# A change to a kernel

A Trainium2 kernel in raw Bass. Each change is traced through the code before it is run; then its result is given, and at the end why.

## The inputs

The reference program's inputs, by name, type and shape:

~~~text
x: float32 [8, 256, 256]
ctx_768: float32 [8, 120, 192]
L0_xattn_W_proj: float32 [192, 256]
L0_xattn_b_proj: float32 [256]
L0_xattn_g_state: float32 [256]
L0_xattn_beta_state: float32 [256]
L0_xattn_g_input: float32 [256]
L0_xattn_beta_input: float32 [256]
L0_xattn_g_out: float32 [256]
L0_xattn_beta_out: float32 [256]
L0_xattn_W_u: float32 [512, 256]
L0_xattn_b_u: float32 [256]
L0_xattn_W_r: float32 [512, 256]
L0_xattn_b_r: float32 [256]
L0_xattn_W_n: float32 [512, 256]
L0_xattn_b_n: float32 [256]
L1_xattn_ln1_g: float32 [256]
L1_xattn_ln1_b: float32 [256]
L1_xattn_a1_Wq: float32 [256, 1024]
L1_xattn_a1_Wk: float32 [256, 1024]
L1_xattn_a1_Wv: float32 [256, 1024]
L1_xattn_a1_Wo: float32 [1024, 256]
L1_xattn_a1_bo: float32 [256]
L1_xattn_ln2_g: float32 [256]
L1_xattn_ln2_b: float32 [256]
L1_xattn_a2_Wq: float32 [256, 1024]
L1_xattn_a2_Wk: float32 [192, 1024]
L1_xattn_a2_Wv: float32 [192, 1024]
L1_xattn_a2_Wo: float32 [1024, 256]
L1_xattn_a2_bo: float32 [256]
L1_xattn_ln3_g: float32 [256]
L1_xattn_ln3_b: float32 [256]
L1_xattn_ff_Wp: float32 [256, 2048]
L1_xattn_ff_bp: float32 [2048]
L1_xattn_ff_Wo: float32 [1024, 256]
L1_xattn_ff_bo: float32 [256]
~~~

## The kernel

This version passes the check below. Parts that the changes do not touch are left out, as marked.

~~~python
from collections import namedtuple
from contextlib import ExitStack
import concourse.bass as bass
from concourse import mybir
F32 = mybir.dt.float32
F32R = mybir.dt.float32r
ALU = mybir.AluOpType
ACT = mybir.ActivationFunctionType
AX = mybir.AxisListType
B, S, D = 8, 256, 256
SC, DC = 120, 192
HEADS, DH = 16, 64
PAIRS = HEADS // 2
FF = 1024
KT = D // 128
NT = S // 128
EPS = 1e-5
L0B = 2
L0T = L0B * NT
# ... lines 20 to 22 left out
VW = 3 * DH
# ... lines 24 to 33 left out
KTILES = {"L0_xattn_W_proj": 2, "L0_xattn_W_r": 4, "L0_xattn_W_u": 4, "L0_xattn_W_n": 4,
          "L1_xattn_a1_Wq": 2, "L1_xattn_a1_Wk": 2, "L1_xattn_a1_Wv": 2, "L1_xattn_a1_Wo": PAIRS,
          "L1_xattn_a2_Wq": 2, "L1_xattn_a2_Wk": 2, "L1_xattn_a2_Wv": 2, "L1_xattn_a2_Wo": PAIRS,
          "L1_xattn_ff_Wp": 2, "L1_xattn_ff_Wo": FF // 128}
NCOL = {w: D if w.startswith("L0") or w.endswith("Wo") else 2 * FF if w.endswith("Wp") else HEADS * DH for w in KTILES}
# ... lines 39 to 65 left out
Phase = namedtuple("Phase", "n cols gamma beta bias wo")
A1 = Phase(1, S, "L1_xattn_ln1_g", "L1_xattn_ln1_b", "L1_xattn_a1_bo", "L1_xattn_a1_Wo")
A2 = Phase(2, SC, "L1_xattn_ln2_g", "L1_xattn_ln2_b", "L1_xattn_a2_bo", "L1_xattn_a2_Wo")
FFN = Phase(3, 0, "L1_xattn_ln3_g", "L1_xattn_ln3_b", "L1_xattn_ff_bo", "L1_xattn_ff_Wo")
STEPS = 2 * B * PAIRS
def phase_of(b):
    return (A1, A2, FFN)[b // B]
def products_until(b, g):
    if b < B:
        return PAIRS * b + g + 1
    return PAIRS * B + 6 * (b - B) + (2, 2, 3, 3, 5, 5, 6, 6)[g]
def key_product(b, c):
    return PAIRS * B + 6 * (b - B) + (1, 4)[c]
def query_product(b, c):
    return PAIRS * B + 6 * (b - B) + (2, 3, 5, 6)[c]
# ... lines 81 to 86 left out
def build(nc, x, ctx_p, weights, params, rows, ident_in, x1_dram, x2_dram, x3_dram, out):
    es = ExitStack()
    with es:
        def sb(name, shape, dt=F32, where=es):
            return where.enter_context(nc.sbuf_tensor(name, shape, dt))
# ... lines 92 to 98 left out
        ident = sb("ident", [128, 128])
# ... lines 100 to 109 left out
        ones = sb("ones", [128, S])
# ... lines 111 to 157 left out
            keep = sb("l0_keep", [128, KT, L0T * 128], where=l0)
            cand = sb("l0_cand", [128, KT, L0T * 128], where=l0)
            x1o = sb("l0_out", [128, L0T, D], where=l0)
        with ExitStack() as l1:
            xin = sb("x_in", [128, NT, D], where=l1)
            xhat = sb("xhat", [128, NT, D], where=l1)
            hf = xhat
            xb = sb("x_plus_bias", [128, 2, NT, D], where=l1)
            hh = sb("hT_hi", [128, 2, KT, S], F32R, where=l1)
            hl = sb("hT_lo", [128, 2, KT, S], F32R, where=l1)
            xo = sb("x_out", [128, NT, D], where=l1)
            with ExitStack() as att:
                qkh = sb("qkT_hi", [128, PAIRS, 2, S], F32R, where=att)
                qkl = sb("qkT_lo", [128, PAIRS, 2, S], F32R, where=att)
                vh = sb("v_hi", [128, NT, PAIRS * VW], F32R, where=att)
                vl = sb("v_lo", [128, NT, PAIRS * VW], F32R, where=att)
                p = sb("p", [128, 2, 2, NT * S], where=att)
                pTh = sb("pT_hi", [128, 2, 2, NT * S], F32R, where=att)
                pTl = sb("pT_lo", [128, 2, 2, NT * S], F32R, where=att)
# ... lines 177 to 184 stand in the diff
                cin = sb("ctx_in", [SC, D], where=att)
                ch = sb("cT_hi", [128, KT, SC], F32R, where=att)
                cl = sb("cT_lo", [128, SC], F32R, where=att)
            kdh = qkh[:, :, 1, 0:2 * SC]
            kdl = qkl[:, :, 1, 0:2 * SC]
            gl = p[:, 0, 0, :].rearrange("p (a n) -> p a n", a=2)
            fu = p[:, 0, 1, :].rearrange("p (a n) -> p a n", a=2)
            fh = qkh[:, :, 0, :]
            fl = qkl[:, :, 0, :]
        bank = [es.enter_context(nc.psum_tensor(f"bank{i}", [128, 512], F32)) for i in range(8)]
        consts_in = sem("consts_in")
        passed = sem("passed")
        neg_half_ready = sem("neg_half_ready")
        half_b_ready = sem("half_b_ready")
        zeros_ready = sem("zeros_ready")
        staged = [sem(f"weights_staged{i}") for i in range(STAGES)]
        w_hi_ready = sem("w_hi_ready")
        w_ready = sem("w_ready")
        z = {n: sem("l0_" + n) for n in (
            "x_in0", "x_in1", "c_in0", "c_in1", "rows_in", "xT", "cT", "xT_full", "xT_hi", "xT_split", "cT_hi", "cT_split", "stats",
            "rstd", "xhat", "tokT", "tok", "tokT_hi", "tokT_split", "tok_full", "tok_hi", "tok_split", "scores",
            "negmax", "exp", "pT", "pT_hi", "pT_split", "routed", "rstats", "rrstd", "rhat", "psT", "ps_full",
            "ps_hi", "ps_split", "inT", "in_full", "in_hi", "in_split", "gate_r", "tanh_r", "rps", "rps_hi",
            "rps_split", "gate_u", "tanh_u", "kept", "gate_n", "cand", "new_step", "new", "new_tok", "ostats", "orstd",
            "ohat", "scaled", "out", "stored")}
# ... lines 210 to 218 stand in the diff
        def load_weights(sp, first, last):
            for n in range(first, last):
                if n >= STAGES:
                    sp.wait_ge(w_ready, n - STAGES + 1)
                for c, col, width, at, twice in UNITS[n].src:
                    dst, src, done = stage[:, n % STAGES, at:at + width], weights[c][:, col:col + width], staged[n % STAGES]
                    if twice:
                        sp.dma_start(dst[0:RC, :], src[0:RC, :]).then_inc(done, 16)
                        sp.dma_start(dst[RC:2 * RC, :], src[0:RC, :]).then_inc(done, 16)
                    else:
                        sp.dma_start(dst, src).then_inc(done, 16)
        def unit_of(buf, n):
            u = UNITS[n]
            part = buf[:, u.at:u.at + u.width].rearrange("p (a n) -> p a n", a=2)
            return part[:, :, u.half * HALF:(u.half + 1) * HALF]
        def weights_hi(act, n):
            act.wait_ge(staged[n % STAGES], staged_until(n))
            src, dst = stage[:, n % STAGES, :].rearrange("p (a n) -> p a n", a=2), unit_of(WH, n)
            if UNITS[n].scaled:
                nc.scalar.mul(dst, src, DH ** -0.5).then_inc(w_hi_ready, 1)
            else:
                nc.scalar.copy(dst, src).then_inc(w_hi_ready, 1)
        def weights_lo(dve, n):
# ... lines 242 to 244 left out
            if UNITS[n].scaled:
                nc.vector.scalar_tensor_tensor(out=dst, in0=src, scalar=DH ** -0.5, in1=hi,
                                               op0=ALU.mult, op1=ALU.subtract).then_inc(w_ready, 1)
# ... lines 248 to 266 left out
        def k_src(b, c, e):
            return k_bank(b, c)[e * DH:(e + 1) * DH, 0:4 * SC].rearrange("p (g n) -> p g n", g=4)
        def k_dst(buf, c, e):
            return buf[e * DH:(e + 1) * DH, 4 * c:4 * c + 4, e * SC:(e + 1) * SC]
# ... lines 271 to 276 left out
        def score_bank(G, e):
            return bank[(2 * G + e) % 3 if G < STEPS // 2 else G % 3]
        def scores_at(G, e, t):
            if G < STEPS // 2:
                return score_bank(G, e)[:, t * S:(t + 1) * S]
            return score_bank(G, e)[:, t * S + e * SC:t * S + (e + 1) * SC]
        def cols_of(G):
            return S if G < STEPS // 2 else SC
# ... lines 285 to 288 left out
        def _(sp):
            for a in (z, y):
                sp.sem_inc(a["stored"], 16)
            def batches(dram, first, n):
                return dram[bass.ds(first, n), :, :].rearrange("b (t p) d -> p (b t) d", p=128)
            def load_x(it):
                if it >= 2:
                    sp.wait_ge(z["xT"], it - 1)
                    sp.wait_ge(z["xhat"], it - 1)
                sp.dma_start(x0[:, it % 2, :, :], batches(x, it * L0B, L0B)).then_inc(z[f"x_in{it % 2}"], 16)
            def load_c(it):
                if it >= 2:
                    sp.wait_ge(z["cT"], it - 1)
                csrc = ctx_p[bass.ds(it * L0B, L0B), :, :].rearrange("b s d -> s b d")
                sp.dma_start(c0[:, it % 2, :, 0:DC], csrc[:, :, 0:DC]).then_inc(z[f"c_in{it % 2}"], 16)
                sp.dma_start(c0[:, it % 2, :, DC:D], csrc[:, :, 128:DC]).then_inc(z[f"c_in{it % 2}"], 16)
            def store_first(it):
                sp.wait_ge(z["out"], it + 1)
                sp.dma_start(batches(x1_dram, it * L0B, L0B), x1o[:, :, :]).then_inc(z["stored"], 16)
            load_c(0)
            sp.dma_start(ident[:, :], ident_in).then_inc(consts_in, 16)
            load_x(0)
            sp.dma_start(pp[:, :], params).then_inc(consts_in, 16)
            load_weights(sp, 0, 1)
            for i in range(len(ROWS)):
                sp.dma_start(row(ROWS[i]), rows[i:i + 1, :].partition_broadcast(128)).then_inc(z["rows_in"], 16)
            load_weights(sp, 1, STAGES)
            load_x(1)
            load_c(1)
            load_weights(sp, STAGES, 12 - STAGES)
# ... lines 319 to 322 left out
            load_weights(sp, 12 - STAGES, 12)
            for it in range(NI):
                store_first(it)
            sp.wait_ge(z["stored"], 16 * (NI + 1))
            source = (x1_dram, x2_dram, x3_dram)
            result = (x2_dram, x3_dram, out)
            def load(b):
                if b >= 1:
                    sp.wait_ge(y["xb"], b)
                    sp.wait_ge(y["xhat"], b * NT)
                if b >= B:
                    sp.wait_ge(y["stored"], 16 * (b - B + 2))
                sp.dma_start(xin[:, :, :], batches(source[b // B], b % B, 1)).then_inc(y["in"], 16)
            def load_context(b):
                if b > B:
                    sp.wait_ge(y["cT"], b - B)
                csrc = ctx_p[bass.ds(b - B, 1), :, :].rearrange("b s d -> (b s) d")
                sp.dma_start(cin[:, 0:DC], csrc[:, 0:DC]).then_inc(y["c_in"], 16)
                sp.dma_start(cin[:, DC:D], csrc[:, 128:DC]).then_inc(y["c_in"], 16)
# ... lines 342 to 365 stand in the diff
            nc.gpsimd.memset(neg_half[:, :], -0.5).then_inc(neg_half_ready, 1)
            pool.wait_ge(neg_half_ready, 1)
            def scale_and_shift(inv, var, shift, nm, stats, done, it):
                pool.wait_ge(stats, it + 1)
                nc.gpsimd.tensor_tensor(inv[:, :], var[:, :], neg_half[:, :], ALU.pow).then_inc(done, 1)
                pool.wait_ge(done, 2 * it + 1)
                nc.gpsimd.tensor_tensor(shift[:, :], nm[:, :], inv[:, :], ALU.mult).then_inc(done, 1)
            def state_scale(it):
                scale_and_shift(rstdx, vx, nmrx, negmx, z["stats"], z["rstd"], it)
            def full_xT(it):
                pool.wait_ge(z["xT_split"], it + 1)
                if it >= 2:
                    pool.wait_ge(z["kept"], it - 1)
                nc.gpsimd.tensor_tensor(xTf[:, it % 2, :, :], xTh[:, :, :].bitcast(F32), xTl[:, :, :].bitcast(F32),
                                        ALU.add).then_inc(z["xT_full"], 1)
            def gain_out(it):
                pool.wait_ge(z["ohat"], it + 1)
                if it == 0:
                    pool.wait_ge(z["rows_in"], 16 * len(ROWS))
                nc.gpsimd.tensor_tensor(x1o[:, :, :], x1o[:, :, :],
                                        row("L0_xattn_g_out").unsqueeze(1).broadcast_to([128, L0T, D]),
                                        ALU.mult).then_inc(z["scaled"], 1)
                pool.wait_ge(z["scaled"], it + 1)
                nc.gpsimd.tensor_tensor(x1o[:, :, :], x1o[:, :, :],
                                        row("L0_xattn_beta_out").unsqueeze(1).broadcast_to([128, L0T, D]),
# ... lines 391 to 404 left out
                if it >= 1:
                    gain_out(it - 1)
            state_scale(0)
            full_xT(0)
            routed_scale(0)
            for it in range(NI):
                first_layer(it)
            out_scale(NI - 1)
            gain_out(NI - 1)
            nc.gpsimd.memset(ones[:, :], 1.0).then_inc(neg_half_ready, 1)
            pool.wait_ge(neg_half_ready, 2)
            def inverse_std(b):
                pool.wait_ge(y["stats"], (b + 1) * 3 * NT)
                nc.gpsimd.tensor_tensor(rstd[:, 0:NT], mv[:, 0:NT, 1], neg_half[:, 0:NT], ALU.pow
                                        ).then_inc(y["rstd"], 1)
            def add_bias(b):
                pool.wait_ge(y["in"], (b + 1) * 16)
                if b >= 2:
                    pool.wait_ge(y["out"], b - 1)
# ... lines 424 to 435 stand in the diff
                pool.wait_ge(y["o_hi"], G + 1)
                nc.gpsimd.tensor_tensor(ol[:, G % PAIRS, :], of[:, :], oh[:, G % PAIRS, :].bitcast(F32),
# ... lines 438 to 444 stand in the diff
                    add_bias(b + 1)
                if G >= 1:
                    split_o(G - 1)
            inverse_std(0)
            add_bias(0)
            for G in range(STEPS):
                step(G)
            for b in range(2 * B, 3 * B):
                if b == 2 * B:
                    split_o(STEPS - 1)
                if b + 1 < 3 * B:
                    inverse_std(b + 1)
                    add_bias(b + 1)
        @block.scalar
        def _(act):
            act.wait_ge(consts_in, 16 * 2)
            iu = KT * PCOLS.index("L0_xattn_b_u")
            nc.scalar.mul(half_b[:, :], pp[:, iu:iu + 2 * KT], 0.5).then_inc(half_b_ready, 1)
            act.wait_ge(half_b_ready, 1)
            def hi_xT(it):
# ... lines 465 to 467 left out
                for kt in range(KT):
                    nc.scalar.copy(xTh[:, kt, :], bank[(5, 0)[kt]][:, :]).then_inc(z["xT_hi"], 1)
            def hi_context(it):
                act.wait_ge(z["cT"], it + 1)
                nc.scalar.copy(cTh[:, :, :], first_c()).then_inc(z["cT_hi"], 1)
# ... lines 473 to 478 left out
            def hi_tokens(it):
                act.wait_ge(z["tok_full"], it + 1)
                nc.scalar.copy(tkh[:, :, :], tkf[:, :, :]).then_inc(z["tok_hi"], 1)
# ... lines 482 to 487 left out
            def hi_pT(it):
                act.wait_ge(z["pT"], it + 1)
                nc.scalar.copy(pTh0[:, :], bank[2][0:SC, :]).then_inc(z["pT_hi"], 1)
            def state_gains(it):
# ... lines 492 to 496 left out
                for kt in range(KT):
                    act.wait_ge(z["ps_full"], KT * it + kt + 1)
                    nc.scalar.copy(psh[:, kt, :], psf[:, kt, :]).then_inc(z["ps_hi"], 1)
            def routed_gains(it):
# ... lines 501 to 505 left out
                for kt in range(KT):
                    act.wait_ge(z["in_full"], KT * it + kt + 1)
                    nc.scalar.copy(inh[:, kt, :], inf[:, kt, :]).then_inc(z["in_hi"], 1)
# ... lines 509 to 583 left out
            normalise_out(NI - 1)
            def prepare(b):
                act.wait_ge(y["h_full"], (b + 1) * KT)
                nc.scalar.copy(hh[:, b % 2, :, :], hf[:, :, :]).then_inc(y["h_hi"], 1)
            def round_context(b):
                act.wait_ge(y["cT"], b - B + 1)
                nc.scalar.copy(ch[:, :, :], c_src()).then_inc(y["cT_hi"], 1)
            def softmax_pair(G):
                cols = cols_of(G)
                for e in range(2):
                    act.wait_ge(y["negmax"], 2 * G + e + 1)
                    for t in range(NT):
                        last = nc.scalar.activation(p[:, G % 2, e, t * cols:(t + 1) * cols],
                                                    scores_at(G, e, t), ACT.Exp,
                                                    bias=negmax[:, G % 2, t, e:e + 1],
                                                    accum_out=expsum[:, G % 2, t, e:e + 1])
                    last.then_inc(y["exp"], 1)
            def round_pT(G):
                r, n = (128, NT * S) if cols_of(G) == S else (SC, S)
# ... lines 603 to 611 stand in the diff
            def round_keys(b, c):
                act.wait_ge(y["qk"], key_product(b, c))
                for e in range(2):
                    last = nc.scalar.copy(k_dst(kdh, c, e), k_src(b, c, e))
                last.then_inc(y["qk_hi"], 1)
            def round_queries(b, c):
                act.wait_ge(y["qk"], query_product(b, c))
                nc.scalar.copy(qkh[:, 2 * c:2 * c + 2, 0, :], q_src(b, c)).then_inc(y["qk_hi"], 1)
            def round_values(b, c):
                act.wait_ge(y["v"], value_product(b, c))
                nc.scalar.copy(v_dst(vh, b, c), v_src(b, c)).then_inc(y["v_hi"], 1)
            def step_self(G):
                b, i = divmod(G, PAIRS)
                turn = b == B - 1
                if i == 4:
                    round_values(b, 1)
                if i == 5:
                    round_values(b, 3)
                if i == 6:
                    if turn:
                        round_queries(B, 0)
                    else:
                        round_values(b + 1, 0)
                if i == 7:
                    round_values(b + 1, 0 if turn else 2)
                round_pT(G)
                softmax_pair(G + 1)
                if i == 3:
                    prepare(b + 1)
                if i <= 4:
                    round_self(b, i + 3)
                elif not turn:
                    round_self(b + 1, i - 5)
                elif i == 5:
                    round_keys(B, 0)
                elif i == 6:
                    round_queries(B, 1)
                if b == 0 and i in (0, 2, 4):
                    weights_hi(act, 9 + i // 2)
                if turn and i <= 2:
# ... lines 652 to 659 stand in the diff
                if i == 4 and more:
                    round_context(b + 1)
                if i == 5 and more:
                    round_keys(b + 1, 0)
                if i == 6 and more:
                    round_values(b + 1, 0)
                round_pT(G)
                if G + 1 < STEPS:
                    softmax_pair(G + 1)
                if i == 3:
                    prepare(b + 1)
                if i == 0:
                    round_keys(b, 1)
                if i in (1, 2):
                    round_queries(b, i + 1)
                if i == 3:
                    round_values(b, 1)
                if i in (5, 6) and more:
                    round_queries(b + 1, i - 5)
                if b == B and i in (3, 4):
                    act.wait_ge(y["wo"], B)
# ... lines 681 to 687 stand in the diff
                    act.wait_ge(y["up"], it * 8 + j + 1)
                    if 8 * it + j >= 2:
                        act.wait_ge(y["glu"], it * 8 + j - 1)
                    nc.scalar.activation(gl[:, j % 2, :], bank[j % 4][:, S:2 * S], ACT.Gelu,
                                         bias=pp[:, NPC - 8 + j:NPC - 7 + j]).then_inc(y["gelu"], 1)
# ... lines 693 to 699 stand in the diff
                    prepare(b + 1)
            def round_f(it, j):
                act.wait_ge(y["glu"], it * 8 + j + 1)
                if it >= 1:
                    act.wait_ge(y["down"], 8 * (it - 1) + j + 1)
                nc.scalar.copy(fh[:, j, :], fu[:, j % 2, :]).then_inc(y["f_hi"], 1)
            act.wait_ge(z["out"], NI)
            weights_hi(act, 8)
            round_context(B)
            prepare(0)
            round_self(0, 0)
            round_values(0, 0)
            round_self(0, 1)
            softmax_pair(0)
            round_values(0, 2)
            round_self(0, 2)
            for G in range(STEPS // 2):
                step_self(G)
            for G in range(STEPS // 2, STEPS):
# ... lines 719 to 722 left out
        def _(dve):
# ... lines 724 to 734 left out
            def normalise(dst, src, stat, inv, n, done):
                for t in range(n):
                    nc.vector.tensor_scalar(dst(t), src(t), stat[:, t, 0:1], inv[:, t:t + 1],
                                            ALU.subtract, ALU.mult).then_inc(done, 1)
# ... lines 739 to 751 left out
            def state_stats(it):
# ... lines 753 to 756 left out
                nc.vector.tensor_scalar(negmx[:, :], mvx[:, :, 0], -1.0, None, ALU.mult)
# ... lines 758 to 776 left out
            def full_tokens(it):
# ... lines 778 to 780 left out
                nc.vector.tensor_tensor(tkf[:, :, :], bank[4][0:SC, :].rearrange("p (b n) -> p b n", b=L0B),
                                        row("L0_xattn_b_proj")[0:SC].unsqueeze(1).broadcast_to([SC, L0B, D]),
# ... lines 783 to 787 left out
            def max_first(it):
# ... lines 789 to 792 left out
                nc.vector.tensor_scalar(nms0[:, :], nm0[:, :], D ** -0.5, None, ALU.mult).then_inc(z["negmax"], 1)
            def lo_pT(it):
                dve.wait_ge(z["pT_hi"], it + 1)
# ... lines 796 to 809 left out
            def routed_stats(it):
                nonlocal steps
                dve.wait_ge(z["exp"], it + 1)
                nc.vector.scalar_tensor_tensor(out=e2[:, :], in0=sum0[:, :], scalar=EPS, in1=sum0[:, :],
                                               op0=ALU.mult, op1=ALU.mult)
# ... lines 815 to 818 left out
                nc.vector.tensor_scalar(negm2[:, :], mv2[:, :, 0], -1.0, None, ALU.mult)
                nc.vector.tensor_tensor(ve2[:, :], mv2[:, :, 1], e2[:, :], ALU.add).then_inc(z["rstats"], 1)
            def out_stats(it):
# ... lines 822 to 825 left out
                nc.vector.tensor_scalar(negm[:, :], mv[:, :, 0], -1.0, None, ALU.mult)
                nc.vector.tensor_scalar(ve[:, :], mv[:, :, 1], 4.0 * EPS, None, ALU.add).then_inc(z["ostats"], 1)
            def first_layer(it):
# ... lines 829 to 838 left out
                for m in range(KT):
                    dve.wait_ge(z["tanh_r"], it * KT + m + 1)
                    nc.vector.scalar_tensor_tensor(out=tr[:, m, :], in0=tr[:, m, :], scalar=1.0, in1=psf[:, m, :],
                                                   op0=ALU.add, op1=ALU.mult).then_inc(z["rps"], 1)
                if front:
                    lo_tokens(it + 1)
                for m in range(KT):
                    dve.wait_ge(z["rps_hi"], it * KT + m + 1)
                    nc.vector.scalar_tensor_tensor(out=rpl[:, m, :], in0=tr[:, m, :], scalar=0.5,
                                                   in1=rph[:, m, :].bitcast(F32), op0=ALU.mult,
# ... lines 849 to 854 left out
                for m in range(KT):
                    dve.wait_ge(z["tanh_u"], it * KT + m + 1)
                    last = nc.vector.scalar_tensor_tensor(out=keep[:, m, :], in0=tu[:, m, :], scalar=-1.0,
                                                          in1=xTf[:, it % 2, m, :], op0=ALU.add, op1=ALU.mult)
# ... lines 859 to 868 left out
                for m in range(KT):
                    dve.wait_ge(z["cand"], it * KT + m + 1)
                    nc.vector.scalar_tensor_tensor(out=cand[:, m, :], in0=tu[:, m, :], scalar=1.0, in1=cand[:, m, :],
                                                   op0=ALU.add, op1=ALU.mult).then_inc(z["new_step"], 1)
# ... lines 873 to 894 left out
            def prepare_stats(b):
                dve.wait_ge(y["in"], 16 * (b + 1))
                statistics(lambda t: xin[:, t, :], mv, NT, y["stats"], b * 3 * NT)
            def prepare_xhat(b):
                dve.wait_ge(y["rstd"], b + 1)
                normalise(lambda t: xhat[:, t, :], lambda t: xin[:, t, :], mv, rstd, NT, y["xhat"])
            def prepare_full(b, bk):
                dve.wait_ge(y["hT"], b + 1)
                for kt in range(KT):
                    nc.vector.tensor_scalar(hf[:, kt, :], bank[bk][:, kt * S:(kt + 1) * S],
                                            pcol(phase_of(b).gamma, kt), pcol(phase_of(b).beta, kt), ALU.mult, ALU.add
# ... lines 906 to 908 left out
                nc.vector.tensor_tensor(hl[:, b % 2, :, :], hf[:, :, :], hh[:, b % 2, :, :].bitcast(F32),
                                        ALU.subtract).then_inc(y["h_split"], 1)
            def context_low(b):
                dve.wait_ge(y["cT_hi"], b - B + 1)
                nc.vector.tensor_tensor(cl[:, :], c_src()[:, 0, :], ch[:, 0, :].bitcast(F32), ALU.subtract)
                nc.vector.tensor_tensor(ch[RC:2 * RC, 1, :], c_src()[RC:2 * RC, 1, :],
                                        ch[RC:2 * RC, 1, :].bitcast(F32), ALU.subtract).then_inc(y["cT_lo"], 1)
            def row_max(G):
                dve.wait_ge(y["scores"], G + 1)
                if cols_of(G) == S:
                    for e in range(2):
                        nc.vector.tensor_reduce(negmax[:, G % 2, :, e],
                                                score_bank(G, e)[:, :].rearrange("p (t n) -> p t n", t=NT),
                                                AX.X, ALU.max, negate=True).then_inc(y["negmax"], 1)
                else:
                    nc.vector.tensor_reduce(
                        negmax[:, G % 2, :, :],
                        score_bank(G, 0)[:, :].rearrange("p (t n) -> p t n", t=NT)[:, :, 0:2 * SC]
                        .rearrange("p t (e n) -> p t e n", e=2), AX.X, ALU.max, negate=True
# ... lines 928 to 934 stand in the diff
                for e in range(2):
                    dve.wait_ge(y["pT_hi"], 2 * G + e + 1)
                    nc.vector.tensor_tensor(pTl[0:r, G % 2, e, 0:n], bank[4 + e][0:r, 0:n],
# ... lines 938 to 947 stand in the diff
                if b < 2 * B:
                    dve.wait_ge(y["wo"], b + 1)
                else:
                    dve.wait_ge(y["down"], 8 * (b - 2 * B + 1))
                for t in range(NT):
                    acc = bank[7][:, t * D:(t + 1) * D] if b < 2 * B else bank[7 - t][:, 0:D]
                    last = nc.vector.tensor_tensor(xo[:, t, :], acc, xb[:, b % 2, t, :], ALU.add)
                last.then_inc(y["out"], 1)
            def self_low(b, g):
                dve.wait_ge(y["qk_hi"], products_until(b, g))
                nc.vector.tensor_tensor(qkl[:, g, :, :], qk_src(), qkh[:, g, :, :].bitcast(F32),
                                        ALU.subtract).then_inc(y["qk_lo"], 1)
            def keys_low(b, c):
                dve.wait_ge(y["qk_hi"], key_product(b, c))
                for e in range(2):
                    last = nc.vector.tensor_tensor(k_dst(kdl, c, e), k_src(b, c, e), k_dst(kdh, c, e).bitcast(F32),
                                                   ALU.subtract)
                last.then_inc(y["qk_lo"], 1)
            def queries_low(b, c):
# ... lines 967 to 974 left out
            def step_self(G):
                b, i = divmod(G, PAIRS)
# ... lines 977 to 1019 left out
            def step_cross(G):
                b, i = divmod(G, PAIRS)
                more = b + 1 < 2 * B
                inverse_sums(G)
                if G + 1 < STEPS:
# ... lines 1025 to 1057 left out
            def zero_keys(c, read):
                dve.wait_ge(y["scores"], read)
                for k_ in (kdh, kdl):
                    nc.vector.memset(k_[0:DH, 4 * c:4 * c + 4, SC:2 * SC].bitcast(F32), 0.0)
                    last = nc.vector.memset(k_[DH:128, 4 * c:4 * c + 4, 0:SC].bitcast(F32), 0.0)
# ... lines 1063 to 1067 left out
            def feed_forward(b):
                it = b - 2 * B
                for j in range(FF // 128):
                    dve.wait_ge(y["gelu"], it * 8 + j + 1)
                    if 8 * it + j >= 2:
                        dve.wait_ge(y["f_lo"], it * 8 + j - 1)
                    nc.vector.scalar_tensor_tensor(out=fu[:, j % 2, :], in0=bank[j % 4][:, 0:S],
                                                   scalar=pp[:, NPC - 16 + j:NPC - 15 + j], in1=gl[:, j % 2, :],
                                                   op0=ALU.add, op1=ALU.mult).then_inc(y["glu"], 1)
                    if j >= 1:
                        f_low(it, j - 1)
                    if it == 0 and j == 1:
                        normalise_o(STEPS - 1)
# ... lines 1081 to 1096 left out
            for v_ in (vh, vl):
                for pr in range(PAIRS):
                    last = nc.vector.memset(v_[:, :, pr * VW + DH:pr * VW + 2 * DH].bitcast(F32), 0.0)
# ... lines 1100 to 1111 left out
            for G in range(STEPS // 2):
                step_self(G)
            for G in range(STEPS // 2, STEPS):
# ... lines 1115 to 1118 left out
        def _(pe):
# ... lines 1120 to 1133 left out
            def first_xT(it):
# ... lines 1135 to 1137 left out
                for t in range(L0T):
                    for kt in range(KT):
                        last = nc.tensor.transpose(bank[(5, 0)[kt]][:, t * 128:(t + 1) * 128],
                                                   x0[:, it % 2, t, kt * 128:(kt + 1) * 128], ident[:, :])
                last.then_inc(z["xT"], 1)
            def first_cT(it):
# ... lines 1144 to 1146 left out
                for c in range(L0B):
                    for kt in range(KT):
                        last = nc.tensor.transpose(bank[4][:, kt * 256 + c * SC:kt * 256 + (c + 1) * SC],
                                                   c0[:, it % 2, c, kt * 128:(kt + 1) * 128], ident[0:SC, 0:SC])
# ... lines 1151 to 1166 left out
            def first_scores(it):
# ... lines 1168 to 1171 left out
                for t in range(L0T):
                    tt, cc = slice(t * 128, (t + 1) * 128), slice(t // NT * SC, (t // NT + 1) * SC)
# ... lines 1174 to 1177 left out
            def first_pT(it):
                pe.wait_ge(z["exp"], it + 1)
                for t in range(L0T):
                    last = nc.tensor.transpose(bank[2][0:SC, t * 128:(t + 1) * 128], p0[:, t, :], ident[:, :])
                last.then_inc(z["pT"], 1)
            def first_routed(it):
# ... lines 1184 to 1189 left out
                for t in range(L0T):
                    tt = slice(t * 128, (t + 1) * 128)
                    last = product(bank[(1, 3)[t // 2]][:, t % 2 * D:(t % 2 + 1) * D],
                                   [((pTh0[:, tt], pTl0[:, tt]), (tkh[:, t // NT, :], tkl[:, t // NT, :]))])
                last.then_inc(z["routed"], 1)
            def state_T(it):
# ... lines 1196 to 1199 left out
                for t in range(L0T):
                    for kt in range(KT):
                        last = nc.tensor.transpose(bank[(5, 0)[kt]][:, t * 128:(t + 1) * 128],
                                                   xh0[:, t, kt * 128:(kt + 1) * 128], ident[:, :])
                last.then_inc(z["psT"], 1)
            def routed_T(it):
                pe.wait_ge(z["rhat"], it + 1)
                for t in range(L0T):
                    for kt in range(KT):
                        last = nc.tensor.transpose(bank[(1, 3)[kt]][:, t * 128:(t + 1) * 128],
                                                   rt[:, t, kt * 128:(kt + 1) * 128], ident[:, :])
                last.then_inc(z["inT"], 1)
            def new_T(it):
                pe.wait_ge(z["new"], KT * (it + 1))
                pe.wait_ge(z["in_full"], KT * min(it + 2, NI))
                for t in range(L0T):
                    for kt in range(KT):
                        last = nc.tensor.transpose(
                            bank[(1, 3)[t // 2]][:, t % 2 * D + kt * 128:t % 2 * D + (kt + 1) * 128],
                            cand[:, kt, t * 128:(t + 1) * 128], ident[:, :])
# ... lines 1220 to 1280 left out
            def prepare(b, bk):
                pe.wait_ge(y["xhat"], NT * (b + 1))
                for t in range(NT):
                    for kt in range(KT):
                        last = nc.tensor.transpose(bank[bk][:, kt * S + t * 128:kt * S + (t + 1) * 128],
                                                   xhat[:, t, kt * 128:(kt + 1) * 128], ident[:, :])
                last.then_inc(y["hT"], 1)
            def context(b):
                pe.wait_ge(y["c_in"], 32 * (b - B + 1))
                for kt in range(KT):
                    last = nc.tensor.transpose(bank[7][:, kt * 256:kt * 256 + SC], cin[:, kt * 128:(kt + 1) * 128],
                                               ident[0:SC, 0:SC])
                last.then_inc(y["cT"], 1)
            def scores(G):
                b, g = divmod(G, PAIRS)
                if 1 <= G < STEPS // 2:
                    pe.wait_ge(y["exp"], 2 * G - 1)
                if G >= STEPS // 2:
                    pe.wait_ge(y["exp"], max(STEPS, 2 * G - 4))
# ... lines 1300 to 1302 left out
                for t in range(NT):
                    tt = slice(t * 128, (t + 1) * 128)
                    if b < B:
                        for n, (lhs, rhs) in enumerate(((qkh, qkh), (qkh, qkl), (qkl, qkh))):
                            for e in range(2):
                                pr = slice(e * DH, (e + 1) * DH)
                                last = nc.tensor.matmul(score_bank(G, e)[:, t * S:(t + 1) * S],
                                                        lhs[pr, g, 0, tt], rhs[pr, g, 1, :],
                                                        start=(n == 0), stop=(n == 2))
                    else:
                        last = product(score_bank(G, 0)[:, t * S:t * S + 2 * SC],
                                       [((qkh[:, g, 0, tt], qkl[:, g, 0, tt]), (kdh[:, g, :], kdl[:, g, :]))])
                last.then_inc(y["scores"], 1)
            def transpose_p(G):
                cols = cols_of(G)
                for e in range(2):
                    pe.wait_ge(y["exp"], 2 * G + e + 1)
                    if G >= 1:
                        pe.wait_ge(y["pT_lo"], 2 * G + e - 1)
                    for t in range(NT):
                        for j in range(NT if cols == S else 1):
                            n = min(cols, 128)
                            last = nc.tensor.transpose(bank[4 + e][0:n, j * S + t * 128:j * S + (t + 1) * 128],
                                                       p[:, G % 2, e, t * cols + j * 128:t * cols + j * 128 + n],
                                                       ident[:, :])
                    last.then_inc(y["pT"], 1)
            def weighted_values(G):
# ... lines 1330 to 1342 stand in the diff
                        vc = slice(g * VW + e * DH, g * VW + e * DH + 128)
                        pc = slice(j * S, (j + 1) * S)
                        terms.append(((vh[0:r, j, vc], vl[0:r, j, vc]), (pTh[0:r, G % 2, e, pc], pTl[0:r, G % 2, e, pc])))
                pe.wait_ge(y["pT_lo"], 2 * G + 2)
                pe.wait_ge(y["v_lo"], values_until(b, g))
                product(bank[6][:, 0:S], terms).then_inc(y["o"], 1)
            def project_out(b, first, last_g):
                if first == 0:
                    if b == 2 * B - 1:
                        pe.wait_ge(y["h_full"], KT * (b + 2))
                    else:
                        pe.wait_ge(y["v_lo"], values_until(b + 1, 0))
                    if b % B == 0:
                        pe.wait_ge(w_ready, 12 if b == 0 else 20)
                for g in range(first, last_g):
                    pe.wait_ge(y["o_lo"], b * PAIRS + g + 1)
                    for t in range(NT):
                        tt = slice(t * 128, (t + 1) * 128)
                        wh, wl = wcols(phase_of(b).wo, g, 0, D)
# ... lines 1362 to 1364 left out
                        last = nc.tensor.matmul(dst, ol[:, g, tt], wh, start=False,
                                                stop=(g == PAIRS - 1 and t == NT - 1))
                if last_g == PAIRS:
                    last.then_inc(y["wo"], 1)
            def hidden(b):
                return [(hh[:, b % 2, kt, :], hl[:, b % 2, kt, :]) for kt in range(KT)]
            def project_self(b, g):
                pe.wait_ge(y["h_split"], b + 1)
                if PAIRS * b + g >= 1:
                    pe.wait_ge(y["qk_lo"], PAIRS * b + g)
# ... lines 1375 to 1377 left out
                for i, w in enumerate((A1W + "q", A1W + "k")):
                    last = product(bank[3][:, i * S:(i + 1) * S],
# ... lines 1380 to 1415 left out
            def project_queries(b, c):
# ... lines 1417 to 1424 left out
                for g in range(2):
                    last = product(q_bank(b, c)[:, g * S:(g + 1) * S],
                                   [(wcols(A2W + "q", kt, (2 * c + g) * 128, 128), h[kt]) for kt in range(KT)])
                last.then_inc(y["qk"], 1)
            def step_self(G):
                b, i = divmod(G, PAIRS)
# ... lines 1431 to 1464 left out
            def step_cross(G):
                b, i = divmod(G, PAIRS)
                more = b + 1 < 2 * B
                if G + 1 < STEPS:
# ... lines 1469 to 1497 left out
            def feed_forward(b):
# ... lines 1499 to 1502 left out
                for j in range(FF // 128):
                    if 8 * it + j >= 4:
                        pe.wait_ge(y["glu"], it * 8 + j - 3)
                    for i in range(2):
                        last = product(bank[j % 4][:, i * S:(i + 1) * S],
                                       [(wcols("L1_xattn_ff_Wp", kt, i * FF + j * 128, 128), hidden(b)[kt])
                                        for kt in range(KT)])
                    last.then_inc(y["up"], 1)
                    if it == 0 and j == 1:
                        weighted_values(STEPS - 1)
# ... lines 1513 to 1523 left out
            def down(it, j):
                pe.wait_ge(y["f_lo"], it * 8 + j + 1)
                for t in range(NT):
# ... lines 1527 to 1543 left out
            for G in range(STEPS // 2):
                step_self(G)
            for G in range(STEPS // 2, STEPS):
# ... lines 1547 to 1549 left out
def kernel(**inputs):
# ... lines 1551 to 1582 left out
    aps = [nc.dram_tensor(n, v.shape, _mybir.dt.float32, kind="ExternalInput").ap() for n, v in arrays.items()]
    mid = [nc.dram_tensor(f"x{i}_dram", (B, S, D), _mybir.dt.float32, kind="Internal").ap() for i in (1, 2, 3)]
    out = nc.dram_tensor("out_0_dram", (B, S, D), _mybir.dt.float32, kind="ExternalOutput").ap()
    build(nc, *aps, *mid, out)
    return _run(nc, [arrays], core_ids=[0]).results[0]["out_0_dram"]
~~~

## The check

Each version is built for the chip and then run in the instruction-level simulator with its race detector on. The run must end, and the outputs must be finite and agree with the reference within bounds. A version can fail by a data race, a semaphore race, a deadlock, NaN or inf, wrong values, a read of memory that it has not written, or a refusal by the build. The simulator fills memory that was never written with NaN and refuses most reads of bytes that still belong to an earlier tile.

## Change 1, to the kernel above

~~~diff
--- before.py
+++ after.py
@@ -177,8 +177,7 @@
                 negmax = sb("negmax", [128, 2, NT, 2], where=att)
                 expsum = sb("expsum", [128, 2, NT, 2], where=att)
                 rs = sb("rsum", [128, 2, NT * 2], where=att)
-                rsw = sb("rsum_wide", [128, 2, NT, 2 * DH], where=att)
-                rT = sb("rsumT", [128, S], where=att)
+                rT = sb("rsumT", [128, 2, S], where=att)
                 of = sb("oT", [128, S], where=att)
                 oh = sb("oT_hi", [128, PAIRS, S], F32R, where=att)
                 ol = sb("oT_lo", [128, PAIRS, S], F32R, where=att)
@@ -210,9 +209,10 @@
         y = {n: sem("l1_" + n) for n in (
             "in", "xb", "stats", "rstd", "xhat", "hT", "h_full", "h_hi", "h_split", "out", "stored", "c_in", "cT",
             "cT_hi", "cT_lo", "qk", "qk_hi", "qk_lo", "v", "v_hi", "v_lo", "scores", "negmax", "exp", "rsum",
-            "rsum_wide", "pT", "pT_hi", "pT_lo", "o", "rT_copied", "o_norm", "o_hi", "o_lo", "wo", "up", "gelu", "glu",
+            "rsum_row", "rT", "pT", "pT_hi", "pT_lo", "o", "o_norm", "o_hi", "o_lo", "wo", "up", "gelu", "glu",
             "f_hi", "f_lo", "down")}
         NI = B // L0B
+        sums_dram = nc.dram_tensor("rsums_dram", (2, 2, S), F32, kind="Internal").ap()
         def wcols(name, kt, lo_col, n):
             a = AT[name] + kt * NCOL[name] + lo_col
             return WH[:, a:a + n], WL[:, a:a + n]
@@ -342,24 +342,47 @@
             def store(b):
                 sp.wait_ge(y["out"], b + 1)
                 sp.dma_start(batches(result[b // B], b % B, 1), xo[:, :, :]).then_inc(y["stored"], 16)
+            def send_sums(G):
+                sp.wait_ge(y["rsum"], G + 1)
+                if G >= 2:
+                    sp.wait_ge(y["rT"], 32 * (G - 1))
+                sp.dma_start(sums_dram[G % 2, :, :].rearrange("e (q t) -> q e t", t=NT),
+                             rs[:, G % 2, :].rearrange("q (e t) -> q e t", e=2)).then_inc(y["rsum_row"], 16)
+            def spread_sums(G):
+                sp.wait_ge(y["rsum_row"], 16 * (G + 1))
+                if G >= 2:
+                    sp.wait_ge(y["o_norm"], G - 1)
+                for e in range(2):
+                    sp.dma_start(rT[e * DH:(e + 1) * DH, G % 2, :], sums_dram[G % 2, e:e + 1, :].partition_broadcast(DH)
+                                 ).then_inc(y["rT"], 16)
             load(0)
             load_context(B)
             load(1)
-            load(2)
-            for b in range(3 * B):
-                if b + 3 < 3 * B:
-                    load(b + 3)
+            for G in range(STEPS):
+                b, i = divmod(G, PAIRS)
+                send_sums(G)
+                if G >= 1:
+                    spread_sums(G - 1)
+                if i == 3 and b >= 1:
+                    store(b - 1)
+                if i == 4:
+                    load(b + 2)
+                if i == 5 and B < b + 2 < 2 * B:
+                    load_context(b + 2)
+                if b == 1 and i < 4:
+                    load_weights(sp, 12 + i, 13 + i)
+                if b == B - 1 and i >= 2 and i < 6:
+                    load_weights(sp, 14 + i, 15 + i)
+                if b == B + 1 and i < 4:
+                    load_weights(sp, 20 + i, 21 + i)
+                if b == 2 * B - 1 and i in (6, 7):
+                    load_weights(sp, 18 + i, 19 + i)
+            spread_sums(STEPS - 1)
+            store(2 * B - 1)
+            for b in range(2 * B, 3 * B):
+                if b + 2 < 3 * B:
+                    load(b + 2)
                 store(b)
-                if B < b + 3 < 2 * B:
-                    load_context(b + 3)
-                if b == 0:
-                    load_weights(sp, 12, 16)
-                if b == 6:
-                    load_weights(sp, 16, 20)
-                if b == 8:
-                    load_weights(sp, 20, 24)
-                if b == 14:
-                    load_weights(sp, 24, 26)
             sp.wait_ge(y["stored"], 16 * (3 * B + 1))
         @block.gpsimd
         def _(pool):
@@ -424,12 +447,6 @@
                 nc.gpsimd.tensor_tensor(xb[:, b % 2, :, :], xin[:, :, :],
                                         row(phase_of(b).bias).unsqueeze(1).broadcast_to([128, NT, D]),
                                         ALU.add).then_inc(y["xb"], 1)
-            def widen_sums(G):
-                pool.wait_ge(y["rsum"], G + 1)
-                nc.gpsimd.tensor_tensor(rsw[:, G % 2, :, :].rearrange("p t (e d) -> p (t e) d", e=2),
-                                        rs[:, G % 2, :].unsqueeze(2).broadcast_to([128, NT * 2, DH]),
-                                        ones[:, :].rearrange("p (n d) -> p n d", d=DH), ALU.mult
-                                        ).then_inc(y["rsum_wide"], 1)
             def split_o(G):
                 pool.wait_ge(y["o_norm"], G + 1)
                 nc.gpsimd.tensor_tensor(oh[:, G % PAIRS, :], of[:, :], ones[:, :], ALU.mult).then_inc(y["o_hi"], 1)
@@ -438,7 +455,6 @@
                                         ALU.subtract).then_inc(y["o_lo"], 1)
             def step(G):
                 b, i = divmod(G, PAIRS)
-                widen_sums(G)
                 if i == 0:
                     inverse_std(b + 1)
                 if i == 3:
@@ -603,9 +619,6 @@
                 for e in range(2):
                     act.wait_ge(y["pT"], 2 * G + e + 1)
                     nc.scalar.copy(pTh[0:r, G % 2, e, 0:n], bank[4 + e][0:r, 0:n]).then_inc(y["pT_hi"], 1)
-            def copy_rT(G):
-                act.wait_ge(y["o"], G + 1)
-                nc.scalar.copy(rT[:, :], bank[6][:, S:2 * S]).then_inc(y["rT_copied"], 1)
             def round_self(b, g):
                 act.wait_ge(y["qk"], products_until(b, g))
                 nc.scalar.copy(qkh[:, g, :, :], qk_src()).then_inc(y["qk_hi"], 1)
@@ -652,8 +665,6 @@
                     weights_hi(act, 12 + i)
                 if turn and i >= 5:
                     weights_hi(act, 10 + i)
-                if G >= 1:
-                    copy_rT(G - 1)
             def step_cross(G):
                 b, i = divmod(G, PAIRS)
                 more = b + 1 < 2 * B
@@ -681,7 +692,6 @@
                     weights_hi(act, 15 + i)
                 if not more and i >= 3:
                     weights_hi(act, 17 + i)
-                copy_rT(G - 1)
             def feed_forward(b):
                 it = b - 2 * B
                 for j in range(FF // 128):
@@ -693,7 +703,6 @@
                     if j >= 1:
                         round_f(it, j - 1)
                     if j == 1 and it == 0:
-                        copy_rT(STEPS - 1)
                         weights_hi(act, 25)
                 round_f(it, FF // 128 - 1)
                 if b + 1 < 3 * B:
@@ -928,7 +937,9 @@
                     ).then_inc(y["negmax"], 2)
             def inverse_sums(G):
                 dve.wait_ge(y["exp"], 2 * G + 2)
-                nc.vector.reciprocal(rs[:, G % 2, :], expsum[:, G % 2, :, :].rearrange("p t e -> p (t e)")
+                if G >= 2:
+                    dve.wait_ge(y["rsum_row"], 16 * (G - 1))
+                nc.vector.reciprocal(rs[:, G % 2, :].rearrange("p (e t) -> p e t", e=2), expsum[:, G % 2, :, :].rearrange("p t e -> p e t")
                                      ).then_inc(y["rsum"], 1)
             def pT_low(G):
                 r, n = (128, NT * S) if cols_of(G) == S else (SC, S)
@@ -938,10 +949,13 @@
                                             pTh[0:r, G % 2, e, 0:n].bitcast(F32),
                                             ALU.subtract).then_inc(y["pT_lo"], 1)
             def normalise_o(G):
-                dve.wait_ge(y["rT_copied"], G + 1)
+                dve.wait_ge(y["rT"], 32 * (G + 1))
+                dve.wait_ge(y["o"], G + 1)
                 if G >= 1:
                     dve.wait_ge(y["o_lo"], G)
-                nc.vector.tensor_tensor(of[:, :], bank[6][:, 0:S], rT[:, :], ALU.mult).then_inc(y["o_norm"], 1)
+                nc.vector.tensor_tensor(of[:, :].rearrange("p (t q) -> p t q", t=NT),
+                                        bank[6][:, 0:S].rearrange("p (t q) -> p t q", t=NT),
+                                        rT[:, G % 2, :].rearrange("p (q t) -> p t q", t=NT), ALU.mult).then_inc(y["o_norm"], 1)
             def residual(b):
                 dve.wait_ge(y["xb"], b + 1)
                 dve.wait_ge(y["stored"], 16 * (b + 1))
@@ -1330,13 +1344,10 @@
                 b, g = divmod(G, PAIRS)
                 cols = cols_of(G)
                 r = min(cols, 128)
-                pe.wait_ge(y["rsum_wide"], G + 1)
                 if G == 0:
                     pe.wait_ge(zeros_ready, 1)
                 if G >= 1:
                     pe.wait_ge(y["o_norm"], G)
-                for t in range(NT):
-                    nc.tensor.transpose(bank[6][:, S + t * 128:S + (t + 1) * 128], rsw[:, G % 2, t, :], ident[:, :])
                 terms = []
                 for e in range(2):
                     for j in range(NT if cols == S else 1):
~~~

### Trace

1. The hunks, in the diff's order.
- `rsw` goes; `rT` becomes `[128, 2, S]`.
- Semaphores `rsum_wide` and `rT_copied` go, `rsum_row` and `rT` come; a DRAM tensor `sums_dram` (2, 2, S) comes.
- SP gains `send_sums` and `spread_sums`, and its loop runs over G with the loads, stores and weights placed inside.
- Pool loses `widen_sums`.
- ACT loses `copy_rT` and its three calls.
- `inverse_sums` writes `rs` in (e t) order and waits on `rsum_row`.
- `normalise_o` waits on `rT` and `o` and reads `rT[:, G % 2, :]` with a permuted view.
- PE loses the wait on `rsum_wide` and the transposes into `bank[6][:, S:2 * S]`.

2. Does the layout survive the round trip? `rs` now holds column e*2+t for query q. The DRAM row e takes it at q*2+t, from "e (q t) -> q e t". `spread_sums` copies row e to partitions e*64 to e*64+63. `normalise_o` views it as "p (q t) -> p t q" against `bank[6]` columns t*128+q. Head e sits in partitions e*64 onward, because `vc` starts at g*VW + e*DH and the middle block of v is zeroed. Element q=5, t=1, e=1: `rs[5]` column 3, DRAM row 1 column 11, `rT[64:128]` column 11, multiplied into `of` column 133. The values line up.

3. Legality. The DVE product has one PSUM input and one SBUF input, both from partition 0; output is fp32 in SBUF. The DMAs touch SBUF and DRAM only, with partitions in dim 0. `partition_broadcast` on a [1, S] slice has the form used for `rows`. `ones` is still read by `split_o`, and its memset remains. Space: `rsw` gave back 2 KiB per partition and `rT` grew by 1 KiB.

4. Are the slots reused safely? `rs` slot G%2 is rewritten after a wait for `rsum_row` at 16*(G-1), meant as sends 0 to G-2. The DRAM slot is rewritten by `send_sums(G)` after `rT` at 32*(G-1), meant as spreads 0 to G-2. The `rT` slot is rewritten by `spread_sums(G)` after `o_norm` at G-1, which is `normalise_o(G-2)`. `bank[6]` is rewritten after `o_norm` at G. The counts are the intended ones; what remains is whether each count can come only from those increments.

5. Take `rsum_row`. SP at G=0: `send_sums(0)` waits `rsum` 1 and issues a DMA with +16. No spread follows. At G=1: `send_sums(1)` waits `rsum` 2 and issues another DMA with +16 on the same semaphore. Then `spread_sums(0)` executes `sp.wait_ge(y["rsum_row"], 16 * (G + 1))`, that is 16.
Is send 0 complete before send 1 is issued? `send_sums(1)` has no other wait, since `if G >= 2` is false. `rsum` 2 comes from `inverse_sums(1)`, which waits `exp` 4 and, below G=2, nothing on `rsum_row`. `normalise_o(0)` cannot lie in between: it needs `rT` 32, which SP issues only after `send_sums(1)`. So two DMAs are in flight on one semaphore.

6. Does issuing both from SP order them? The Trainium skill's DMA page says completion is not FIFO per issuing engine, that engines of one transfer finish independently, and that two DMAs in flight on one semaphore can let a wait pass before the first has landed. Both sends span 128 partitions, so each gives up to sixteen separate +1 writes. Sixteen can be ten of send 0 and six of send 1. `spread_sums(0)` then reads `sums_dram[0]` while part of send 0 is still being written. This is not closed by any printed line.

7. A middle trip, G=10: `send_sums(10)` waits `rsum` 11 and `rT` 288 (spreads 0 to 8). `rT` 288 required spread 8, hence send 8. Send 9 was issued in the trip before; `inverse_sums(10)` waits `rsum_row` 144, sends 0 to 8 only. `spread_sums(9)` then waits 160, the count of sends 0 to 9. The DVE wait in `inverse_sums` is nominally for older sends too: at G=2 it waits 16.

8. Take `rT`. Spread k is issued at trip k+1 after `send_sums(k+1)` waited `rT` 32*k for k at least 1, so earlier spreads have landed. Within one spread both halves are wanted. That part closes for k up to 126. The last call, `spread_sums(STEPS - 1)`, follows no send: it waits `rsum_row` 2048 and `o_norm` 126, neither of which needs spread 126 landed. So `normalise_o(126)`, waiting 32*127, may count increments of spread 127. This is a second case of the same kind, at the tail.

9. Can SP block forever? `load(b + 2)` at i=4 waits `xb` at b+2, given by `add_bias(b + 1)` in Pool's step i=3, whose `out` wait is at b. `store(b - 1)` at i=3 also waits `out` b. For b+2 at least 8, `stored` needs store b+2-B, issued long before. `load_context(b + 2)` waits a context transposed by about step 4 of batch b. Weight units 12 to 15 at b=1 follow conversions 9 to 11 in b=0. In batch 7, unit 19 may wait for unit 15, rounded by ACT at i=5; STAGES and the DVE call sites are left out, so that ordering cannot be completed here. No printed cycle appears.

10. Removed blocks. The wait on `o` moved into `normalise_o`, so the PSUM read still follows the product. ACT's read of `bank[6]` in `copy_rT` is gone. `expsum` is safe: `softmax_pair(G+2)` needs `negmax` from a later DVE instruction. `rT` is written in all 128 partitions by two spreads before use, if the counts are honest.

11. Weighing. The arithmetic and the buffers hold. The first fault met is in trips 0 and 1: a wait for 16 on `rsum_row` while sends 0 and 1 are both outstanding, so different increments can meet it. It is structural and does not depend on the schedule. The stale DRAM read is its consequence and needs unlucky timing; the tail of `rT` comes much later. The unseen weight order is the remaining doubt. The forecast is a semaphore race; a pass would require the detector to treat DMAs of one queue as finishing in order.

Verdict before the run: it fails with a semaphore race (chance of passing: 14 in 100).

### Result

The version failed with a semaphore race.

~~~text
SemaphoreRace: SP (I-134) waits for semaphore $195 l1_rsum_row >= 16, which can be met by SP (I-130) (incremented it to 16) and also by SP (I-132) (incremented it to 32): on hardware the wait may pass after either.
~~~

## Trying a fix

Step 5 found it: I-130 is send 0, I-132 send 1, and I-134 `spread_sums(0)` waiting for 16 on `l1_rsum_row`. Each send must be issued after the previous one's full count; one SP wait also covers `inverse_sums`. Step 8's `rT` tail needs the same.

~~~diff
--- before.py
+++ after.py
@@ -345,4 +345,6 @@
             def send_sums(G):
                 sp.wait_ge(y["rsum"], G + 1)
+                if G >= 1:
+                    sp.wait_ge(y["rsum_row"], 16 * G)
                 if G >= 2:
                     sp.wait_ge(y["rT"], 32 * (G - 1))
@@ -351,4 +353,6 @@
             def spread_sums(G):
                 sp.wait_ge(y["rsum_row"], 16 * (G + 1))
+                if G >= 1:
+                    sp.wait_ge(y["rT"], 32 * G)
                 if G >= 2:
                     sp.wait_ge(y["o_norm"], G - 1)
~~~

Send G now follows the 16*G increments of sends 0 to G-1, and spread G follows the 32*G of earlier spreads, so every later increment comes after those a wait counts. Both new waits name DMAs that SP has already issued, so they add no cycle. The remaining risk is a fault behind the first one, chiefly the order of weight unit 19 against unit 15 in batch 7, which rests on left-out lines. Chance of passing: 83 in 100.

The patched version passed the check.

The pass confirms that ordering each send behind the last one's full count removes the reported race (the patched version was not run on a chip). It cures the fault and gives up the overlap of `send_sums(1)` with send 0. Inside the loop the new `rT` wait repeats the one in `send_sums`; it adds order only at `spread_sums(STEPS - 1)`, and no run tested that hunk alone.

## Why change 1 failed

The deciding rule is in the Trainium skill's DMA page: completion is not FIFO per issuing engine, and increments of two transfers in flight can jointly fill a count. Before the change the sums reached `rT` through compute instructions alone, so no DMA count guarded them.

On a chip the result can be wrong (not run): the wait may pass with part of send 0 unlanded, so `spread_sums(0)` would copy stale bytes of `sums_dram` into `rT`.

The trace in hindsight. Step 5 decided it; step 6 supplied the rule (step 7's 288, 144 and 160 recount correctly).

In the patched version step 7's inference that `rT` 288 required send 8 holds, since send 9 is issued only after send 8 has landed.

Step 8's second fault, `spread_sums(STEPS - 1)` issued with spread 126 possibly in flight, was not reported by the failing run. The patched version lacks it: that call first waits for `rT` at 32*127, which is 4064.

Step 9 rested on left-out lines for the weight order and, for "about step 4", on PE's call of `context`, which is left out too; the patched version leaves SP's load order alone and passes, which settles that doubt for the simulator only. Step 10's `expsum` claim leaned on DVE call sites partly left out.

To carry over. When a change sends successive DMAs through one semaphore, check for each wait whether a later DMA that the wait does not count can be issued before the awaited one has landed; if so, issue the later one only after the earlier one's full count, or give each in-flight slot its own semaphore, and check the call after the loop separately.
